# Two-layer CIN recommendation tower in raw Bass: ordering of the transposed Gram buffer on ScalarE and of the id staging before the GpSimd gathers

A Trainium2 kernel in raw Bass, reviewed for correctness before it was run.

## The reference

~~~python
import numpy as np
import jax
import jax.numpy as jnp
def _softmax(x, axis=-1):
    return jax.nn.softmax(x, axis=axis)
def _gelu(x):
    return jax.nn.gelu(x, approximate=True)
def _silu(x):
    return jax.nn.silu(x)
def _sigmoid(x):
    return jax.nn.sigmoid(x)
def _layernorm(x, axis=-1, eps=1e-05):
    m = jnp.mean(x, axis=axis, keepdims=True)
    v = jnp.var(x, axis=axis, keepdims=True)
    return (x - m) / jnp.sqrt(v + eps)
def _scatter_add(tgt, idx, src, axis=0):
    return tgt.at[idx].add(src)
def _segment_sum(src, seg, n):
    return jax.ops.segment_sum(src, seg, n)
kernel_name = 'mk_dlrm_tower_d1_rec_r8_ec3b63'
def setup_inputs(seed: int=0):
    np.random.seed(seed)
    _w = jnp.asarray
    def _rec_inputs():
        import jax
        import jax.numpy as jnp
        _tk = jax.random.key(seed)
        dense_ctx = jax.random.normal(jax.random.fold_in(_tk, 190), (2048, 16), jnp.float32)
        ids = jnp.stack([jax.random.randint(jax.random.fold_in(_tk, 200 + f), (2048,), 0, v, jnp.int32) for f, v in enumerate([125000, 12500, 1250, 125000, 12500, 12500, 125000, 12500, 1000, 125000, 1250, 12500, 125000, 1250, 12500, 12500, 1250, 12500, 12500, 1250, 1000, 125000, 1250, 12500, 12500, 1000, 1250, 125000, 12500, 1000, 12500, 1000, 1250, 12500, 12500, 1250, 125000, 1250, 12500])], axis=1)
        tbl_0 = 0.05 * jax.random.normal(jax.random.fold_in(_tk, 500 + 0), (125000, 16), jnp.float32)
        tbl_1 = 0.05 * jax.random.normal(jax.random.fold_in(_tk, 500 + 1), (12500, 16), jnp.float32)
        tbl_2 = 0.05 * jax.random.normal(jax.random.fold_in(_tk, 500 + 2), (1250, 16), jnp.float32)
        tbl_3 = 0.05 * jax.random.normal(jax.random.fold_in(_tk, 500 + 3), (125000, 16), jnp.float32)
        tbl_4 = 0.05 * jax.random.normal(jax.random.fold_in(_tk, 500 + 4), (12500, 16), jnp.float32)
        tbl_5 = 0.05 * jax.random.normal(jax.random.fold_in(_tk, 500 + 5), (12500, 16), jnp.float32)
        tbl_6 = 0.05 * jax.random.normal(jax.random.fold_in(_tk, 500 + 6), (125000, 16), jnp.float32)
        tbl_7 = 0.05 * jax.random.normal(jax.random.fold_in(_tk, 500 + 7), (12500, 16), jnp.float32)
        tbl_8 = 0.05 * jax.random.normal(jax.random.fold_in(_tk, 500 + 8), (1000, 16), jnp.float32)
        tbl_9 = 0.05 * jax.random.normal(jax.random.fold_in(_tk, 500 + 9), (125000, 16), jnp.float32)
        tbl_10 = 0.05 * jax.random.normal(jax.random.fold_in(_tk, 500 + 10), (1250, 16), jnp.float32)
        tbl_11 = 0.05 * jax.random.normal(jax.random.fold_in(_tk, 500 + 11), (12500, 16), jnp.float32)
        tbl_12 = 0.05 * jax.random.normal(jax.random.fold_in(_tk, 500 + 12), (125000, 16), jnp.float32)
        tbl_13 = 0.05 * jax.random.normal(jax.random.fold_in(_tk, 500 + 13), (1250, 16), jnp.float32)
        tbl_14 = 0.05 * jax.random.normal(jax.random.fold_in(_tk, 500 + 14), (12500, 16), jnp.float32)
        tbl_15 = 0.05 * jax.random.normal(jax.random.fold_in(_tk, 500 + 15), (12500, 16), jnp.float32)
        tbl_16 = 0.05 * jax.random.normal(jax.random.fold_in(_tk, 500 + 16), (1250, 16), jnp.float32)
        tbl_17 = 0.05 * jax.random.normal(jax.random.fold_in(_tk, 500 + 17), (12500, 16), jnp.float32)
        tbl_18 = 0.05 * jax.random.normal(jax.random.fold_in(_tk, 500 + 18), (12500, 16), jnp.float32)
        tbl_19 = 0.05 * jax.random.normal(jax.random.fold_in(_tk, 500 + 19), (1250, 16), jnp.float32)
        tbl_20 = 0.05 * jax.random.normal(jax.random.fold_in(_tk, 500 + 20), (1000, 16), jnp.float32)
        tbl_21 = 0.05 * jax.random.normal(jax.random.fold_in(_tk, 500 + 21), (125000, 16), jnp.float32)
        tbl_22 = 0.05 * jax.random.normal(jax.random.fold_in(_tk, 500 + 22), (1250, 16), jnp.float32)
        tbl_23 = 0.05 * jax.random.normal(jax.random.fold_in(_tk, 500 + 23), (12500, 16), jnp.float32)
        tbl_24 = 0.05 * jax.random.normal(jax.random.fold_in(_tk, 500 + 24), (12500, 16), jnp.float32)
        tbl_25 = 0.05 * jax.random.normal(jax.random.fold_in(_tk, 500 + 25), (1000, 16), jnp.float32)
        tbl_26 = 0.05 * jax.random.normal(jax.random.fold_in(_tk, 500 + 26), (1250, 16), jnp.float32)
        tbl_27 = 0.05 * jax.random.normal(jax.random.fold_in(_tk, 500 + 27), (125000, 16), jnp.float32)
        tbl_28 = 0.05 * jax.random.normal(jax.random.fold_in(_tk, 500 + 28), (12500, 16), jnp.float32)
        tbl_29 = 0.05 * jax.random.normal(jax.random.fold_in(_tk, 500 + 29), (1000, 16), jnp.float32)
        tbl_30 = 0.05 * jax.random.normal(jax.random.fold_in(_tk, 500 + 30), (12500, 16), jnp.float32)
        tbl_31 = 0.05 * jax.random.normal(jax.random.fold_in(_tk, 500 + 31), (1000, 16), jnp.float32)
        tbl_32 = 0.05 * jax.random.normal(jax.random.fold_in(_tk, 500 + 32), (1250, 16), jnp.float32)
        tbl_33 = 0.05 * jax.random.normal(jax.random.fold_in(_tk, 500 + 33), (12500, 16), jnp.float32)
        tbl_34 = 0.05 * jax.random.normal(jax.random.fold_in(_tk, 500 + 34), (12500, 16), jnp.float32)
        tbl_35 = 0.05 * jax.random.normal(jax.random.fold_in(_tk, 500 + 35), (1250, 16), jnp.float32)
        tbl_36 = 0.05 * jax.random.normal(jax.random.fold_in(_tk, 500 + 36), (125000, 16), jnp.float32)
        tbl_37 = 0.05 * jax.random.normal(jax.random.fold_in(_tk, 500 + 37), (1250, 16), jnp.float32)
        tbl_38 = 0.05 * jax.random.normal(jax.random.fold_in(_tk, 500 + 38), (12500, 16), jnp.float32)
        _rk = jax.random.fold_in(_tk, 7)
        W_top1 = 0.0606339 * jax.random.normal(jax.random.fold_in(_tk, 801), (272, 512), jnp.float32)
        W_top2 = 0.0441942 * jax.random.normal(jax.random.fold_in(_tk, 802), (512, 256), jnp.float32)
        W_top3 = 0.0625 * jax.random.normal(jax.random.fold_in(_tk, 803), (256, 1), jnp.float32)
        b_top1 = jnp.zeros((512,), jnp.float32)
        b_top2 = jnp.zeros((256,), jnp.float32)
        return (dense_ctx, ids, tbl_0, tbl_1, tbl_2, tbl_3, tbl_4, tbl_5, tbl_6, tbl_7, tbl_8, tbl_9, tbl_10, tbl_11, tbl_12, tbl_13, tbl_14, tbl_15, tbl_16, tbl_17, tbl_18, tbl_19, tbl_20, tbl_21, tbl_22, tbl_23, tbl_24, tbl_25, tbl_26, tbl_27, tbl_28, tbl_29, tbl_30, tbl_31, tbl_32, tbl_33, tbl_34, tbl_35, tbl_36, tbl_37, tbl_38, W_top1, b_top1, W_top2, b_top2, W_top3)
    dense_ctx, ids, tbl_0, tbl_1, tbl_2, tbl_3, tbl_4, tbl_5, tbl_6, tbl_7, tbl_8, tbl_9, tbl_10, tbl_11, tbl_12, tbl_13, tbl_14, tbl_15, tbl_16, tbl_17, tbl_18, tbl_19, tbl_20, tbl_21, tbl_22, tbl_23, tbl_24, tbl_25, tbl_26, tbl_27, tbl_28, tbl_29, tbl_30, tbl_31, tbl_32, tbl_33, tbl_34, tbl_35, tbl_36, tbl_37, tbl_38, W_top1, b_top1, W_top2, b_top2, W_top3 = _rec_inputs()
    def _L0_rec_setup():
        import jax, jax.numpy as jnp
        import numpy as np
        B, M0, D = (256, 39, 16)
        CIN_SIZE = [128, 128]
        def _cin(inputs, weights):
            X0 = inputs
            Xi = inputs
            res = []
            for W in weights:
                mi = Xi.shape[1]
                z = jnp.einsum('bmd,bnd->bdmn', X0, Xi)
                z = z.reshape(z.shape[0], z.shape[1], M0 * mi)
                Xi = jnp.einsum('bdp,po->bod', z, W)
                res.append(Xi)
            res = jnp.concatenate(res, axis=1)
            return jnp.sum(res, axis=-1)
        key = jax.random.key(seed)
        k1, k2, k3 = jax.random.split(key, 3)
        inputs = jax.random.normal(k1, (B, M0, D), dtype=jnp.float32)
        W0 = jax.random.normal(k2, (M0 * M0, CIN_SIZE[0]), dtype=jnp.float32) * 0.05
        W1 = jax.random.normal(k3, (M0 * CIN_SIZE[0], CIN_SIZE[1]), dtype=jnp.float32) * 0.05
        return {'inputs': inputs, 'W0': W0, 'W1': W1}
    _L0_rec_all = _L0_rec_setup()
    _L0_rec_in = {k: v for k, v in _L0_rec_all.items() if k in ('W0', 'W1')}
    del _L0_rec_all
    return {'dense_ctx': dense_ctx, 'ids': ids, 'tbl_0': tbl_0, 'tbl_1': tbl_1, 'tbl_2': tbl_2, 'tbl_3': tbl_3, 'tbl_4': tbl_4, 'tbl_5': tbl_5, 'tbl_6': tbl_6, 'tbl_7': tbl_7, 'tbl_8': tbl_8, 'tbl_9': tbl_9, 'tbl_10': tbl_10, 'tbl_11': tbl_11, 'tbl_12': tbl_12, 'tbl_13': tbl_13, 'tbl_14': tbl_14, 'tbl_15': tbl_15, 'tbl_16': tbl_16, 'tbl_17': tbl_17, 'tbl_18': tbl_18, 'tbl_19': tbl_19, 'tbl_20': tbl_20, 'tbl_21': tbl_21, 'tbl_22': tbl_22, 'tbl_23': tbl_23, 'tbl_24': tbl_24, 'tbl_25': tbl_25, 'tbl_26': tbl_26, 'tbl_27': tbl_27, 'tbl_28': tbl_28, 'tbl_29': tbl_29, 'tbl_30': tbl_30, 'tbl_31': tbl_31, 'tbl_32': tbl_32, 'tbl_33': tbl_33, 'tbl_34': tbl_34, 'tbl_35': tbl_35, 'tbl_36': tbl_36, 'tbl_37': tbl_37, 'tbl_38': tbl_38, 'W_top1': W_top1, 'b_top1': b_top1, 'W_top2': W_top2, 'b_top2': b_top2, 'W_top3': W_top3, 'L0_rec_W0': _L0_rec_in['W0'], 'L0_rec_W1': _L0_rec_in['W1']}
def reference(dense_ctx, ids, tbl_0, tbl_1, tbl_2, tbl_3, tbl_4, tbl_5, tbl_6, tbl_7, tbl_8, tbl_9, tbl_10, tbl_11, tbl_12, tbl_13, tbl_14, tbl_15, tbl_16, tbl_17, tbl_18, tbl_19, tbl_20, tbl_21, tbl_22, tbl_23, tbl_24, tbl_25, tbl_26, tbl_27, tbl_28, tbl_29, tbl_30, tbl_31, tbl_32, tbl_33, tbl_34, tbl_35, tbl_36, tbl_37, tbl_38, W_top1, b_top1, W_top2, b_top2, W_top3, L0_rec_W0, L0_rec_W1):
    import jax
    import jax.numpy as jnp
    def _L0_rec_ref(inputs, W0, W1):
        import jax, jax.numpy as jnp
        import numpy as np
        B, M0, D = (256, 39, 16)
        CIN_SIZE = [128, 128]
        def _cin(inputs, weights):
            X0 = inputs
            Xi = inputs
            res = []
            for W in weights:
                mi = Xi.shape[1]
                z = jnp.einsum('bmd,bnd->bdmn', X0, Xi)
                z = z.reshape(z.shape[0], z.shape[1], M0 * mi)
                Xi = jnp.einsum('bdp,po->bod', z, W)
                res.append(Xi)
            res = jnp.concatenate(res, axis=1)
            return jnp.sum(res, axis=-1)
        return _cin(inputs, [W0, W1])
    e = jnp.stack([tbl_0[ids[:, 0]], tbl_1[ids[:, 1]], tbl_2[ids[:, 2]], tbl_3[ids[:, 3]], tbl_4[ids[:, 4]], tbl_5[ids[:, 5]], tbl_6[ids[:, 6]], tbl_7[ids[:, 7]], tbl_8[ids[:, 8]], tbl_9[ids[:, 9]], tbl_10[ids[:, 10]], tbl_11[ids[:, 11]], tbl_12[ids[:, 12]], tbl_13[ids[:, 13]], tbl_14[ids[:, 14]], tbl_15[ids[:, 15]], tbl_16[ids[:, 16]], tbl_17[ids[:, 17]], tbl_18[ids[:, 18]], tbl_19[ids[:, 19]], tbl_20[ids[:, 20]], tbl_21[ids[:, 21]], tbl_22[ids[:, 22]], tbl_23[ids[:, 23]], tbl_24[ids[:, 24]], tbl_25[ids[:, 25]], tbl_26[ids[:, 26]], tbl_27[ids[:, 27]], tbl_28[ids[:, 28]], tbl_29[ids[:, 29]], tbl_30[ids[:, 30]], tbl_31[ids[:, 31]], tbl_32[ids[:, 32]], tbl_33[ids[:, 33]], tbl_34[ids[:, 34]], tbl_35[ids[:, 35]], tbl_36[ids[:, 36]], tbl_37[ids[:, 37]], tbl_38[ids[:, 38]]], axis=1)
    z = _L0_rec_ref(e, L0_rec_W0, L0_rec_W1)
    z = z.reshape(z.shape[0], -1)
    h = jnp.concatenate([z, dense_ctx], axis=1)
    h = jnp.maximum(h @ W_top1 + b_top1, 0.0)
    h = jnp.maximum(h @ W_top2 + b_top2, 0.0)
    y = h @ W_top3
    return y
_drawn_inputs = setup_inputs
def setup_inputs(seed=0):
    import zlib
    import numpy as np
    out = dict(_drawn_inputs(seed))
    spreads = {'b_top1': (0.0, 0.1), 'b_top2': (0.0, 0.1)}
    factors = {'tbl_0': 4.756,
     'tbl_1': 5.219,
     'tbl_2': 4.546,
     'tbl_3': 4.908,
     'tbl_4': 4.951,
     'tbl_5': 5.202,
     'tbl_6': 4.857,
     'tbl_7': 4.769,
     'tbl_8': 5.018,
     'tbl_9': 4.456,
     'tbl_10': 5.062,
     'tbl_11': 4.931,
     'tbl_12': 4.478,
     'tbl_13': 4.342,
     'tbl_14': 4.657,
     'tbl_15': 4.834,
     'tbl_16': 5.192,
     'tbl_17': 4.833,
     'tbl_18': 4.999,
     'tbl_19': 5.133,
     'tbl_20': 4.864,
     'tbl_21': 4.894,
     'tbl_22': 4.651,
     'tbl_23': 4.649,
     'tbl_24': 4.668,
     'tbl_25': 4.448,
     'tbl_26': 5.012,
     'tbl_27': 4.999,
     'tbl_28': 4.881,
     'tbl_29': 4.755,
     'tbl_30': 4.918,
     'tbl_31': 4.565,
     'tbl_32': 5.003,
     'tbl_33': 4.999,
     'tbl_34': 4.623,
     'tbl_35': 4.825,
     'tbl_36': 4.726,
     'tbl_37': 4.898,
     'tbl_38': 5.058,
     'L0_rec_W1': 5.348}
    for name, (base, spread) in spreads.items():
        noise = np.random.default_rng([zlib.crc32(name.encode()), seed]).standard_normal(out[name].shape)
        drawn = base * np.exp(spread * noise) if base else spread * noise
        out[name] = jnp.asarray(drawn.astype(out[name].dtype))
    for name, factor in factors.items():
        out[name] = (out[name] * factor).astype(out[name].dtype)
    return out
~~~

## The kernel before

This version failed with a data race:

~~~text
RaceCondition: Single-core race (core 0)
WRITE(gt) without proper synchronization with prior op READ(gt) which is Activation instruction #777, but this WRITE is only synchronized with Activation instructions through #776.
Prior Instruction I-4039 : ACT TensorCopy wait:S[h1_summed]>=14 out=[dt.float32@r1_set:[[128, 128], [1, 128]]] in=[dt.float32@gt_set+4992:[[5120, 128], [1, 128]]]  update:S[r1_copied]++1
Current Instruction I-4041 : ACT TensorCopy wait:S[g_summed]>=241 out=[dt.float32@gt_set:[[5120, 128], [128, 40], [1, 8]]] in=[dt.float32@gps0_set:[[512, 128], [1, 40], [40, 8]]]  update:S[g_even]++1
~~~

~~~python
from contextlib import ExitStack
import concourse.bass as bass
from concourse import mybir
F32 = mybir.dt.float32
F32R = mybir.dt.float32r
I32 = mybir.dt.int32
ALU = mybir.AluOpType
ACT = mybir.ActivationFunctionType
P = 128
BATCH, FIELDS, D = 2048, 39, 16
CH = 128
TILES = BATCH // P
QUARTERS = 4
DQ = D // QUARTERS
COLS = DQ * P
SHIFTS = (FIELDS + 1) // 2
PAIRS = SHIFTS * FIELDS
CHUNKS = PAIRS // P
REST = PAIRS - CHUNKS * P
RROWS = 32
ZROW = CHUNKS * P + 3 * RROWS
EXT = FIELDS + SHIFTS - 1
GB = P // D
GROUPS = P // GB
MX = FIELDS + 1
ZBANKS = 4
FILLS = CHUNKS + 1
H1, H2 = 512, 256
PRIOR = 3
FIRST_PAIR, LAST_PAIR = 2, TILES // 2
def dlrm_tower(nc, ids, dense_ctx, tables, w0_first, w0_second, w1, w_top1, b_top1, w_top2, b_top2, w_top3, y):
    with ExitStack() as ctx:
        def sb(name, shape, dt=F32):
            return ctx.enter_context(nc.sbuf_tensor(name, shape, dt))
        def bank(name):
            return ctx.enter_context(nc.psum_tensor(name, [P, 512], F32))
        def sem(name):
            return ctx.enter_context(nc.semaphore(name))
        ids_all = sb("ids_all", [P, TILES, FIELDS], I32)
        ids_tile = [sb(f"ids_tile{u}", [P, FIELDS], I32) for u in range(2)]
        emb = [sb(f"emb{u}", [P, FIELDS, D]) for u in range(2)]
        xext = [sb(f"xext{u}", [P, D, EXT]) for u in range(2)]
        prod = [sb(f"prod{u}", [P, DQ, ZROW]) for u in range(2)]
        zt = [sb(f"zt{u}", [P, CHUNKS, COLS]) for u in range(2)]
        ztrest = [sb(f"ztrest{u}", [3 * RROWS, COLS], F32R) for u in range(2)]
        x1t = sb("x1t", [P, P, D])
        x1 = sb("x1", [P, GROUPS, CH])
        xdiag = sb("xdiag", [P, GROUPS, GB, MX])
        gt = sb("gt", [P, MX, P])
        r1 = sb("r1", [P, P])
        r2 = sb("r2", [P, P])
        h1 = sb("h1", [P, H1 // P, P])
        h2 = sb("h2", [P, H2 // P, P])
        y_sb = sb("y_sb", [1, BATCH])
        w0 = sb("w0", [P, CHUNKS, CH])
        w0b = sb("w0b", [P, CHUNKS, CH])
        w0rest = sb("w0rest", [3 * RROWS, CH])
        w0restb = sb("w0restb", [3 * RROWS, CH])
        w0restr = sb("w0restr", [3 * RROWS, CH], F32R)
        w1_sb = sb("w1_sb", [P, FIELDS, CH])
        wt1 = sb("wt1", [P, 2, H1])
        wt1c = sb("wt1c", [D, H1])
        wt2 = sb("wt2", [P, H1 // P, H2])
        wt3 = sb("wt3", [P, H2 // P, 1])
        b1_sb = sb("b1_sb", [P, H1 // P])
        b2_sb = sb("b2_sb", [P, H2 // P])
        dense = sb("dense", [P, TILES, D])
        denset = sb("denset", [D, BATCH])
        ident = sb("ident", [P, P])
        xrows = nc.dram_tensor("xrows", [TILES, P, D, FIELDS], F32, kind="Internal").ap()
        zps = [bank(f"zps{k}") for k in range(ZBANKS)]
        x1ps = bank("x1ps")
        gps = [bank(f"gps{k}") for k in range(2)]
        mps = bank("mps")
        ids_in = sem("ids_in")
        ids_copied = sem("ids_copied")
        ident_made = sem("ident_made")
        diag_made = sem("diag_made")
        w0_in, w0b_in, rest_in = sem("w0_in"), sem("w0b_in"), sem("rest_in")
        w1_in, top_in, dense_in = sem("w1_in"), sem("top_in"), sem("dense_in")
        pads_made = sem("pads_made")
        w0_made = sem("w0_made")
        dense_turned, dense_copied = sem("dense_turned"), sem("dense_copied")
        emb_in = [sem(f"emb_in{u}") for u in range(2)]
        xext_made = sem("xext_made")
        rows_out = [sem(f"rows_out{u}") for u in range(2)]
        diag_in = [sem(f"diag_in{h}") for h in range(2)]
        prod_made = sem("prod_made")
        z_turned = sem("z_turned")
        zt_copied = sem("zt_copied")
        rest_split = sem("rest_split")
        x1_summed = sem("x1_summed")
        x1t_copied = sem("x1t_copied")
        x1_turned = sem("x1_turned")
        x1_copied = sem("x1_copied")
        g_summed = sem("g_summed")
        g_even, g_odd = sem("g_even"), sem("g_odd")
        r1_copied = sem("r1_copied")
        r2_summed, r2_copied = sem("r2_summed"), sem("r2_copied")
        h1_summed, h1_made = sem("h1_summed"), sem("h1_made")
        h2_summed, h2_made = sem("h2_summed"), sem("h2_made")
        y_summed, y_copied = sem("y_summed"), sem("y_copied")
        y_out = sem("y_out")
        def live(j, u, back):
            return not isinstance(j, int) or 0 <= 2 * j + u - back < TILES
        def wait(eng, semaphore, value):
            if not isinstance(value, int) or value > 0:
                eng.wait_ge(semaphore, value)
        def run(eng, step):
            for j in range(FIRST_PAIR):
                step(j, 0)
                step(j, 1)
            with eng.Fori(FIRST_PAIR, LAST_PAIR) as j:
                step(j, 0)
                step(j, 1)
            step(LAST_PAIR, 0)
            step(LAST_PAIR, 1)
            step(LAST_PAIR + 1, 0)
        block = ctx.enter_context(nc.Block())
        @block.sync
        def _(sp):
            sp.dma_start(ids_all[:], ids.rearrange("(t p) f -> p t f", p=P)).then_inc(ids_in, 16)
            sp.dma_start(w0[:], w0_first[0:CHUNKS * P, :].rearrange("(c k) n -> k c n", k=P)).then_inc(w0_in, 16)
            sp.dma_start(w0b[FIELDS:P, 0, :], w0_second[0:P - FIELDS, :]).then_inc(w0b_in, 16)
            sp.dma_start(w0b[:, 1:CHUNKS, :], w0_second[P - FIELDS:CHUNKS * P - FIELDS, :]
                         .rearrange("(c k) n -> k c n", k=P)).then_inc(w0b_in, 16)
            sp.wait_ge(pads_made, 3)
            for k in range(3):
                rows = slice(k * RROWS, k * RROWS + REST)
                sp.dma_start(w0rest[rows, :], w0_first[CHUNKS * P:PAIRS, :]).then_inc(rest_in, 16)
                sp.dma_start(w0restb[rows, :], w0_second[CHUNKS * P - FIELDS:PAIRS - FIELDS, :]).then_inc(rest_in, 16)
            sp.dma_start(dense[:], dense_ctx.rearrange("(t p) k -> p t k", p=P)).then_inc(dense_in, 16)
            sp.dma_start(wt1[:], w_top1[0:2 * CH, :].rearrange("(c k) n -> k c n", k=P)).then_inc(top_in, 16)
            sp.dma_start(wt1c[:], w_top1[2 * CH:2 * CH + D, :]).then_inc(top_in, 16)
            sp.dma_start(wt2[:], w_top2.rearrange("(c k) n -> k c n", k=P)).then_inc(top_in, 16)
            sp.dma_start(wt3[:].rearrange("k c n -> k (c n)"), w_top3).then_inc(top_in, 16)
            sp.dma_start(b1_sb[:], b_top1).then_inc(top_in, 16)
            sp.dma_start(b2_sb[:], b_top2).then_inc(top_in, 16)
            sp.dma_start(w1_sb[:], w1.rearrange("(m n) o -> n m o", m=FIELDS)).then_inc(w1_in, 16)
            sp.wait_ge(diag_made, 4)
            blocks = xrows.rearrange("t (g e) d m -> t e d g m", e=GB)
            def step(j, u):
                t = 2 * j + u
                if not live(j, u, 0):
                    return
                sp.wait_ge(xext_made, 2 * t + 2)
                sp.dma_start(xrows[bass.ds(t, 1), :, :, :].rearrange("t p d m -> (t p) d m"),
                             xext[u][:, :, 0:FIELDS]).then_inc(rows_out[u], 16)
                sp.wait_ge(rows_out[u], 16 * j + 16)
                for h in range(2):
                    if live(j, u, 1):
                        sp.wait_ge(g_summed, GROUPS * (t - 1) + (h + 1) * (GROUPS // 2))
                    half = slice(h * (GROUPS // 2), (h + 1) * (GROUPS // 2))
                    for e in range(GB):
                        sp.dma_start(xdiag[e * D:(e + 1) * D, half, e, 0:FIELDS],
                                     blocks[bass.ds(t, 1), e, :, half, :].rearrange("t d g m -> (t d) g m")
                                     ).then_inc(diag_in[h], 16)
            run(sp, step)
            sp.wait_ge(y_copied, TILES)
            sp.dma_start(y.rearrange("b o -> o b"), y_sb[:]).then_inc(y_out, 16)
            sp.wait_ge(y_out, 16)
        @block.gpsimd
        def _(pool):
            pool.memset(ident[:], 0.0).then_inc(ident_made, 1)
            pool.wait_ge(ident_made, 1)
            pool.affine_select(out=ident[:], in_=ident[:], compare_op=ALU.not_equal, fill=1.0, base=0,
                               pattern=[[-1, P]], channel_multiplier=1).then_inc(ident_made, 1)
            pool.wait_ge(ids_in, 16)
            def gather(t, u):
                pool.tensor_copy(ids_tile[u][:], ids_all[:, t, :]).then_inc(ids_copied, 1)
                pool.wait_ge(ids_copied, t + 1)
                for f in range(FIELDS):
                    pool.indirect_dma_start(emb[u][:, f, :], None, tables[f],
                                            bass.IndirectOffsetOnAxis(ap=ids_tile[u][:, f:f + 1], axis=0)
                                            ).then_inc(emb_in[u], 16)
            gather(0, 0)
            pool.memset(xdiag[:], 0.0).then_inc(diag_made, 1)
            pool.wait_ge(diag_made, 1)
            ones = xdiag[:, :, :, FIELDS]
            pool.memset(ones, 1.0).then_inc(diag_made, 1)
            pool.wait_ge(diag_made, 2)
            pool.affine_select(out=ones, in_=ones, compare_op=ALU.is_ge, fill=0.0, base=0,
                               pattern=[[0, GROUPS], [-D, GB]], channel_multiplier=1).then_inc(diag_made, 1)
            pool.wait_ge(diag_made, 3)
            pool.affine_select(out=ones, in_=ones, compare_op=ALU.is_ge, fill=0.0, base=D - 1,
                               pattern=[[0, GROUPS], [D, GB]], channel_multiplier=-1).then_inc(diag_made, 1)
            gather(1, 1)
            with pool.Fori(1, TILES // 2) as j:
                for u in range(2):
                    t = 2 * j + u
                    pool.wait_ge(xext_made, 2 * (t - 1))
                    pool.tensor_copy(ids_tile[u][:], ids_all[:, bass.ds(t, 1), :]
                                     .rearrange("p t f -> p (t f)")).then_inc(ids_copied, 1)
                    pool.wait_ge(ids_in, 16)
                    pool.wait_ge(ids_copied, t + 1)
                    for f in range(FIELDS):
                        pool.indirect_dma_start(emb[u][:, f, :], None, tables[f],
                                                bass.IndirectOffsetOnAxis(ap=ids_tile[u][:, f:f + 1], axis=0)
                                                ).then_inc(emb_in[u], 16)
        @block.tensor
        def _(pe):
            pe.wait_ge(ident_made, 2)
            pe.wait_ge(dense_in, 16)
            for k in range(4):
                if k >= 2:
                    pe.wait_ge(dense_copied, k - 1)
                for a in range(4):
                    last = pe.transpose(gps[k % 2][0:D, a * P:(a + 1) * P], dense[:, 4 * k + a, :], ident[:])
                last.then_inc(dense_turned, 1)
            pe.wait_ge(dense_copied, 4)
            pe.wait_ge(w0_made, 4)
            pe.wait_ge(w1_in, 16)
            pe.wait_ge(top_in, 16 * 6)
            def turn_products(t, i, q):
                z = prod[q % 2]
                pe.wait_ge(prod_made, i + 1)
                for c in range(FILLS):
                    n = FILLS * q + c
                    wait(pe, zt_copied, FILLS * i + c + 1 - ZBANKS)
                    if (c + FILLS - ZBANKS) % FILLS == FILLS - 1:
                        wait(pe, rest_split, i)
                    out = zps[n % ZBANKS]
                    for d in range(DQ):
                        if c < CHUNKS:
                            last = pe.transpose(out[:, d * P:(d + 1) * P], z[:, d, c * P:(c + 1) * P], ident[:])
                        else:
                            last = pe.transpose(out[0:3 * RROWS, d * P:(d + 1) * P], z[:, d, CHUNKS * P:ZROW], ident[:])
                    last.then_inc(z_turned, 1)
            def layer1(i, q):
                pe.wait_ge(zt_copied, FILLS * (i + 1))
                pe.wait_ge(rest_split, i + 1)
                wait(pe, x1t_copied, i)
                for c in range(CHUNKS):
                    pe.matmul(x1ps[:], w0[:, c, :], zt[q % 2][:, c, :], start=(c == 0), stop=False)
                pe.matmul(x1ps[:], w0restr[:], ztrest[q % 2][:], start=False, stop=True).then_inc(x1_summed, 1)
            def turn_x1(t):
                pe.wait_ge(x1t_copied, QUARTERS * (t + 1))
                for k in range(4):
                    if k < 2:
                        wait(pe, g_even if k == 0 else g_odd, 8 * t)
                    else:
                        pe.wait_ge(x1_copied, 4 * t + k - 1)
                    for a in range(4):
                        g = 4 * k + a
                        group = x1t[:, g * GB:(g + 1) * GB, :].rearrange("n b d -> n (b d)")
                        last = pe.transpose(gps[k % 2][:, a * CH:(a + 1) * CH], group, ident[:])
                    last.then_inc(x1_turned, 1)
            def sum_g(t, r):
                for g in range(4 * r, 4 * r + 4):
                    if g % 4 == 0:
                        pe.wait_ge(x1_copied, 4 * t + g // 4 + 1)
                    if g % 8 == 0:
                        pe.wait_ge(diag_in[g // 8], 16 * GB * (t + 1))
                    if g < 2:
                        pe.wait_ge(x1_copied, 4 * t + 3 + g)
                    elif g % 2 == 0:
                        pe.wait_ge(g_even, 8 * t + g // 2)
                    else:
                        pe.wait_ge(g_odd, 8 * t + g // 2)
                    pe.matmul(gps[g % 2][:, 0:GB * MX], x1[:, g, :], xdiag[:, g, :, :].rearrange("p b m -> p (b m)"),
                              start=True, stop=True).then_inc(g_summed, 1)
            def layer2(t):
                pe.wait_ge(g_even, 8 * (t + 1))
                pe.wait_ge(g_odd, 8 * (t + 1))
                wait(pe, y_copied, t)
                for m in range(FIELDS):
                    last = pe.matmul(mps[:, 0:P], w1_sb[:, m, :], gt[:, m, :], start=(m == 0), stop=(m == FIELDS - 1))
                last.then_inc(r2_summed, 1)
            def top1(t):
                pe.wait_ge(r1_copied, t + 1)
                pe.wait_ge(r2_copied, t + 1)
                for k in range(H1 // P):
                    cols = slice(k * P, (k + 1) * P)
                    pe.matmul(mps[:, cols], wt1[:, 0, cols], r1[:], start=True, stop=False)
                    pe.matmul(mps[:, cols], wt1[:, 1, cols], r2[:], start=False, stop=False)
                    last = pe.matmul(mps[:, cols], wt1c[:, cols], denset[:, bass.ds(t * P, P)], start=False, stop=True)
                last.then_inc(h1_summed, 1)
            def top2(t):
                pe.wait_ge(h1_made, (H1 // P) * (t + 1))
                for k in range(H2 // P):
                    cols = slice(k * P, (k + 1) * P)
                    for c in range(H1 // P):
                        last = pe.matmul(mps[:, cols], wt2[:, c, cols], h1[:, c, :], start=(c == 0),
                                         stop=(c == H1 // P - 1))
                last.then_inc(h2_summed, 1)
            def top3(t):
                pe.wait_ge(h2_made, (H2 // P) * (t + 1))
                for c in range(H2 // P):
                    last = pe.matmul(mps[0:1, 0:P], wt3[:, c, :], h2[:, c, :], start=(c == 0), stop=(c == H2 // P - 1))
                last.then_inc(y_summed, 1)
            def step(j, u):
                t = 2 * j + u
                for q in range(QUARTERS):
                    i = QUARTERS * t + q
                    if live(j, u, 0):
                        turn_products(t, i, q)
                    if live(j, u, 0 if q else 1):
                        layer1(i - 1, (q - 1) % QUARTERS)
                    if q == 0:
                        if live(j, u, 3):
                            top3(t - 3)
                        if live(j, u, 2):
                            sum_g(t - 2, 3)
                    if q == 1:
                        if live(j, u, 2):
                            layer2(t - 2)
                        if live(j, u, 1):
                            turn_x1(t - 1)
                    if q == 2 and live(j, u, 2):
                        top1(t - 2)
                    if q == 3 and live(j, u, 2):
                        top2(t - 2)
                    if q > 0 and live(j, u, 1):
                        sum_g(t - 1, q - 1)
            run(pe, step)
        @block.scalar
        def _(act):
            def lay_out(j, u):
                t = 2 * j + u
                act.wait_ge(emb_in[u], 16 * FIELDS * (j + 1))
                wait(act, prod_made, QUARTERS * (t - 1))
                wait(act, rows_out[u], 16 * j)
                turned = emb[u][:].rearrange("b m d -> b d m")
                act.copy(xext[u][:, :, 0:FIELDS], turned).then_inc(xext_made, 1)
                act.copy(xext[u][:, :, FIELDS:EXT], turned[:, :, 0:EXT - FIELDS]).then_inc(xext_made, 1)
            def copy_g(t, r):
                for g in range(4 * r, 4 * r + 4, 2):
                    act.wait_ge(g_summed, GROUPS * t + g + 1)
                    act.copy(gt[:, :, g * GB:(g + 1) * GB],
                             gps[g % 2][:, 0:GB * MX].rearrange("n (b m) -> n m b", b=GB)).then_inc(g_even, 1)
            def step(j, u):
                t = 2 * j + u
                for q in range(QUARTERS):
                    i = QUARTERS * t + q
                    if q == 1 and live(j, u, 2):
                        act.wait_ge(g_odd, 8 * (t - 1))
                        wait(act, g_even, 8 * (t - 1))
                        wait(act, h1_summed, t - 2)
                        act.copy(r1[:], gt[:, FIELDS, :]).then_inc(r1_copied, 1)
                    if live(j, u, 0):
                        for c in range(FILLS):
                            act.wait_ge(z_turned, FILLS * i + c + 1)
                            if c == 0:
                                wait(act, x1_summed, i - 1)
                            src = zps[(FILLS * q + c) % ZBANKS]
                            if c < CHUNKS:
                                act.copy(zt[q % 2][:, c, :], src[:]).then_inc(zt_copied, 1)
                            else:
                                act.copy(ztrest[q % 2][:], src[0:3 * RROWS, :]).then_inc(zt_copied, 1)
                    if live(j, u, 0 if q else 1):
                        act.wait_ge(x1_summed, i)
                        if q == 1:
                            wait(act, x1_turned, 4 * t)
                        k = (q - 1) % QUARTERS
                        act.copy(x1t[:, :, k * DQ:(k + 1) * DQ].rearrange("n b d -> n d b"),
                                 x1ps[:].rearrange("n (d b) -> n d b", d=DQ)
                                 ).then_inc(x1t_copied, 1)
                    if q == 2 and live(j, u, 2):
                        act.wait_ge(h1_summed, t - 1)
                        for k in range(H1 // P):
                            act.activation(h1[:, k, :], mps[:, k * P:(k + 1) * P], ACT.Relu,
                                           bias=b1_sb[:, k:k + 1]).then_inc(h1_made, 1)
                    if q == 3 and live(j, u, 2):
                        act.wait_ge(h2_summed, t - 1)
                        for k in range(H2 // P):
                            act.activation(h2[:, k, :], mps[:, k * P:(k + 1) * P], ACT.Relu,
                                           bias=b2_sb[:, k:k + 1]).then_inc(h2_made, 1)
                    if q == 0:
                        if live(j, u, 3):
                            act.wait_ge(y_summed, t - 2)
                            act.copy(y_sb[:, bass.ds((t - 3) * P, P)], mps[0:1, 0:P]).then_inc(y_copied, 1)
                        if live(j, u, 2):
                            copy_g(t - 2, 3)
                    elif live(j, u, 1):
                        copy_g(t - 1, q - 1)
                    if q == 2 and live(j, u, -1):
                        lay_out(j + u, 1 - u)
            act.wait_ge(top_in, 16 * 6)
            lay_out(0, 0)
            for j in range(FIRST_PAIR):
                step(j, 0)
                step(j, 1)
            with act.Fori(FIRST_PAIR, LAST_PAIR - 1) as j:
                step(j, 0)
                step(j, 1)
            for j in range(LAST_PAIR - 1, LAST_PAIR + 1):
                step(j, 0)
                step(j, 1)
            step(LAST_PAIR + 1, 0)
        @block.vector
        def _(dve):
            for u in range(2):
                for k in range(3):
                    first = CHUNKS * P + k * RROWS
                    dve.memset(prod[u][:, :, first + REST:first + RROWS], 0.0)
            dve.memset(w0b[0:FIELDS, 0, :], 0.0).then_inc(pads_made, 1)
            dve.memset(w0rest[:], 0.0).then_inc(pads_made, 1)
            dve.memset(w0restb[:], 0.0).then_inc(pads_made, 1)
            dve.wait_ge(w0_in, 16)
            dve.wait_ge(w0b_in, 32)
            dve.wait_ge(pads_made, 3)
            dve.tensor_tensor(w0[:], w0[:], w0b[:], ALU.add).then_inc(w0_made, 1)
            dve.wait_ge(rest_in, 16 * 6)
            dve.tensor_tensor(w0rest[:], w0rest[:], w0restb[:], ALU.add).then_inc(w0_made, 1)
            dve.wait_ge(w0_made, 2)
            dve.tensor_copy(w0restr[:], w0rest[:]).then_inc(w0_made, 1)
            dve.wait_ge(w0_made, 3)
            low = slice(2 * RROWS, 3 * RROWS)
            dve.tensor_tensor(w0restr[low, :], w0rest[low, :], w0restr[low, :], ALU.subtract).then_inc(w0_made, 1)
            for k in range(4):
                dve.wait_ge(dense_turned, k + 1)
                dve.tensor_copy(denset[:, k * 512:(k + 1) * 512], gps[k % 2][0:D, :]).then_inc(dense_copied, 1)
            def products(t, i, q, u):
                dve.wait_ge(xext_made, 2 * t + 2)
                wait(dve, z_turned, FILLS * (i - 1))
                x = xext[u][:, q * DQ:(q + 1) * DQ, 0:FIELDS]
                row, dstep = x.ap[0], x.ap[1]
                fixed = bass.AP(x.tensor, x.offset, [row, dstep, [0, SHIFTS], [1, FIELDS]])
                shifted = bass.AP(x.tensor, x.offset, [row, dstep, [1, SHIFTS], [1, FIELDS]])
                out = prod[q % 2][:, :, 0:PAIRS].rearrange("b d (s m) -> b d s m", s=SHIFTS)
                dve.tensor_tensor(out, fixed, shifted, ALU.mult)
                x = xext[u][:, q * DQ:(q + 1) * DQ, FIELDS - REST:FIELDS]
                fixed = bass.AP(x.tensor, x.offset, [row, dstep, [0, 2], [1, REST]])
                shifted = bass.AP(x.tensor, x.offset + SHIFTS - 1, [row, dstep, [0, 2], [1, REST]])
                out = prod[q % 2][:, :, CHUNKS * P + RROWS:ZROW].rearrange("b d (k r) -> b d k r", k=2)[:, :, :, 0:REST]
                dve.tensor_tensor(out, fixed, shifted, ALU.mult).then_inc(prod_made, 1)
            def copy_g(t, r):
                for g in range(4 * r + 1, 4 * r + 4, 2):
                    dve.wait_ge(g_summed, GROUPS * t + g + 1)
                    if g == 1:
                        wait(dve, r1_copied, t)
                    dve.tensor_copy(gt[:, :, g * GB:(g + 1) * GB],
                                    gps[g % 2][:, 0:GB * MX].rearrange("n (b m) -> n m b", b=GB)).then_inc(g_odd, 1)
            def step(j, u):
                t = 2 * j + u
                for q in range(QUARTERS):
                    i = QUARTERS * t + q
                    if q < QUARTERS - 1 and live(j, u, 0):
                        products(t, i + 1, q + 1, u)
                    if q == QUARTERS - 1 and live(j, u, -1):
                        products(t + 1, i + 1, 0, 1 - u)
                    if live(j, u, 0):
                        dve.wait_ge(zt_copied, FILLS * (i + 1))
                        low = slice(RROWS, 2 * RROWS)
                        rest = ztrest[q % 2]
                        dve.tensor_tensor(rest[low, :], zps[(FILLS * q + CHUNKS) % ZBANKS][low, :], rest[low, :],
                                          ALU.subtract).then_inc(rest_split, 1)
                    if q == 1:
                        if live(j, u, 2):
                            dve.wait_ge(r2_summed, t - 1)
                            dve.tensor_copy(r2[:], mps[:, 0:P]).then_inc(r2_copied, 1)
                        if live(j, u, 1):
                            for k in range(4):
                                dve.wait_ge(x1_turned, 4 * (t - 1) + k + 1)
                                dve.tensor_copy(x1[:, 4 * k:4 * k + 4, :].rearrange("p g n -> p (g n)"),
                                                gps[k % 2][:]).then_inc(x1_copied, 1)
                    if q == 0:
                        if live(j, u, 2):
                            copy_g(t - 2, 3)
                    elif live(j, u, 1):
                        copy_g(t - 1, q - 1)
            products(0, 0, 0, 0)
            for j in range(FIRST_PAIR):
                step(j, 0)
                step(j, 1)
            with dve.Fori(FIRST_PAIR, LAST_PAIR - 1) as j:
                step(j, 0)
                step(j, 1)
            for j in range(LAST_PAIR - 1, LAST_PAIR + 1):
                step(j, 0)
                step(j, 1)
            step(LAST_PAIR + 1, 0)
def kernel(**inputs):
    import numpy as np
    import concourse.bacc as bacc
    from concourse.bass_utils import run_bass_kernel_spmd
    nc = bacc.Bacc("TRN2", target_bir_lowering=False, num_devices=1)
    arrays = {}
    def given(name, array):
        array = np.ascontiguousarray(array)
        arrays[name] = array
        return nc.dram_tensor(name, array.shape, mybir.dt.from_np(array.dtype), kind="ExternalInput").ap()
    shift, field = np.divmod(np.arange(PAIRS), FIELDS)
    other = (field + shift) % FIELDS
    w0_rows = np.asarray(inputs["L0_rec_W0"])
    args = [
        given("ids_in_dram", inputs["ids"]),
        given("dense_in_dram", inputs["dense_ctx"]),
        [given(f"tbl_{f}_dram", inputs[f"tbl_{f}"]) for f in range(FIELDS)],
        given("w0_first_dram", w0_rows[field * FIELDS + other]),
        given("w0_second_dram", w0_rows[(other * FIELDS + field)[FIELDS:]]),
        given("w1_dram", inputs["L0_rec_W1"]),
        given("w_top1_dram", inputs["W_top1"]),
        given("b_top1_dram", np.asarray(inputs["b_top1"]).reshape(-1, P).T),
        given("w_top2_dram", inputs["W_top2"]),
        given("b_top2_dram", np.asarray(inputs["b_top2"]).reshape(-1, P).T),
        given("w_top3_dram", np.asarray(inputs["W_top3"]).reshape(-1, P).T),
    ]
    y = nc.dram_tensor("y_dram", (BATCH, 1), F32, kind="ExternalOutput").ap()
    dlrm_tower(nc, *args, y)
    result = run_bass_kernel_spmd(nc, [arrays], core_ids=[0])
    return result.results[0]["y_dram"]
~~~

## The change

The version orders ScalarE's even-group writes into `gt` after its own read of the ones row into `r1`, using the `r1_copied` semaphore as VectorE already does for the odd groups. In the GpSimd gather loop it replaces a constant wait with a tiny multiply into `carrier`. That multiply takes the register-valued `ids_copied` wait, so the indirect DMAs behind it start with the ids in place.

~~~diff
--- before.py
+++ after.py
@@ -66,8 +66,9 @@
         b2_sb = sb("b2_sb", [P, H2 // P])
         dense = sb("dense", [P, TILES, D])
         denset = sb("denset", [D, BATCH])
         ident = sb("ident", [P, P])
+        carrier = sb("carrier", [1, 1])
         xrows = nc.dram_tensor("xrows", [TILES, P, D, FIELDS], F32, kind="Internal").ap()
         zps = [bank(f"zps{k}") for k in range(ZBANKS)]
         x1ps = bank("x1ps")
         gps = [bank(f"gps{k}") for k in range(2)]
@@ -190,10 +191,10 @@
                     t = 2 * j + u
                     pool.wait_ge(xext_made, 2 * (t - 1))
                     pool.tensor_copy(ids_tile[u][:], ids_all[:, bass.ds(t, 1), :]
                                      .rearrange("p t f -> p (t f)")).then_inc(ids_copied, 1)
-                    pool.wait_ge(ids_in, 16)
                     pool.wait_ge(ids_copied, t + 1)
+                    pool.tensor_tensor(carrier[:], ident[0:1, 0:1], ident[0:1, 0:1], ALU.mult)
                     for f in range(FIELDS):
                         pool.indirect_dma_start(emb[u][:, f, :], None, tables[f],
                                                 bass.IndirectOffsetOnAxis(ap=ids_tile[u][:, f:f + 1], axis=0)
                                                 ).then_inc(emb_in[u], 16)
@@ -325,8 +326,10 @@
                 act.copy(xext[u][:, :, FIELDS:EXT], turned[:, :, 0:EXT - FIELDS]).then_inc(xext_made, 1)
             def copy_g(t, r):
                 for g in range(4 * r, 4 * r + 4, 2):
                     act.wait_ge(g_summed, GROUPS * t + g + 1)
+                    if g == 0:
+                        wait(act, r1_copied, t)
                     act.copy(gt[:, :, g * GB:(g + 1) * GB],
                              gps[g % 2][:, 0:GB * MX].rearrange("n (b m) -> n m b", b=GB)).then_inc(g_even, 1)
             def step(j, u):
                 t = 2 * j + u
~~~

## The check

The check is the build for the chip, then a run in the instruction-level simulator with its race detector on. The run must end, and the outputs must be finite and agree with the reference within bounds. The ways it can end:

A. it passes
B. a data race: two accesses to the same memory (SBUF, PSUM or DRAM) that nothing orders, a PSUM bank conflict among them
C. a semaphore race: a wait that different increments can meet, or an increment or clear that is not ordered with a wait and can change what the wait sees
D. deadlock or hang: instructions wait on each other for ever, whether the build finds the cycle, the simulator stops, or the run times out
E. NaN or inf turns up in an output or on the way
F. wrong values: finite, but they differ from the reference by more than the check allows
G. a read of memory that was never written or still holds another tile's data, or an access out of bounds
H. the build refuses the kernel: no space, an operand or instruction that the hardware rules do not allow, or a check of the builder such as low-precision accumulation
I. the chip stops the program with an error

## The review, before the run

**`gt` on ScalarE (the reported race).** In step t, quarter 1, ACT runs `act.copy(r1[:], gt[:, FIELDS, :])` for tile t-2, then `copy_g(t - 1, 0)`. In live steps the z copies and the `x1_summed` wait between them closed the order through PE. At t=16 neither runs, so only `g_summed >= 241` stood between.

The new line is `if g == 0: wait(act, r1_copied, t)` with argument 15. `r1_copied` has reached 15 by then (tiles 0 to 14), so the wait covers exactly the offending read and can be met. The same count holds in every step: the argument is t-1 and t-1 copies precede it. At argument 0 the helper skips the wait. The later even groups follow in ACT order. VectorE has the matching wait at `g == 1`.

**`gt` against PE.** `layer2(14)` precedes `sum_g(15, 0)` in PE order, so `g_summed >= 241` covers its reads. The `g_even` and `g_odd` waits before `r1` cover write-after-write and the reads by `r1`.

**The drain, t=16 to 18, which the earlier run did not finish.**
- `gps`: `turn_x1(15)` waits for `g_even` and `g_odd` at 120, then `x1_copied` 61 and 62. `sum_g` g=0 and g=1 wait for 63 and 64; later groups wait for the copy two groups back. Safe.
- `mps`: `layer2(15)` needs `y_copied >= 15`, supplied in step 17 q=0. `top1`, `top2` and `top3` wait for `r2_copied`, `h1_made` and `h2_made`. Safe.
- `r1`: tile 15 waits for `h1_summed >= 15`, after `top1(14)`.
- `r2`: it waits for `r2_summed >= 16`, after `top1(14)` in PE order.
- `h1` and `h2`: rewritten after `h1_summed >= 16` and `h2_summed >= 16`, which follow `top2(14)` and `top3(14)`.
- `x1`: rewritten after `x1_turned`, which follows `sum_g(14, 3)`.
- `y_sb`: columns are disjoint, and SP waits for 16 copies.

Walking PE, ACT and DVE through these steps finds no cycle. PE `layer2(14)` feeds DVE `r2`, then DVE does the `x1` copies, and ACT `r1` needs only `g_odd` and `g_even` at 120 and `h1_summed >= 14`.

**GpSimd loop.** `ids_all` remains covered by the `ids_in` wait before the first gather. `carrier` is rewritten on each half-trip. Before each rewrite Pool waits for the `ids_copied` increment of a `tensor_copy` that follows the previous carrier write. The race report counts synchronisation "through" an instruction number, so that write is covered.

`ident` was written earlier on Pool and is covered the same way. The indirect DMAs read `ids_tile` after the carrier instruction, whose wait is for the staging copy. This is the place that deserves the least trust: the DMAs inherit the wait through Pool order instead of holding it. DMAs f=1 to 38 already relied on an earlier wait in the same stream.

`emb[u]` reuse is held by `xext_made >= 2*(t-1)`, reached only after ACT consumed the whole previous gather.

**Space and operands.** Tiles total about 188,828 bytes per partition including `carrier`, below the roughly 208 KiB that the Trainium skill's SBUF page calls usable. All eight PSUM banks are used, as before. A [1, 1] fp32 `tensor_tensor` on GpSimd touches only SBUF.

**Algebra.** Shifts 0 to 19 over 39 fields give 780 pairs, each unordered pair once. The `w0_second` offset of 39 skips the diagonal. The leftover twelve pairs start at shift 19, field 27, matching `FIELDS - REST`.

Rows [hi, lo, hi] of `ztrest` meet [hi, hi, lo] of `w0restr`, so only lo·lo is dropped. Pads are zeroed on both sides. The block-diagonal `xdiag` with its ones column yields both G and the layer-1 sum. The `w1` order (m n) agrees with the reference.

**Uninitialised reads.** `src[0:3 * RROWS, :]` stops at the written PSUM rows, and `prod` pads are memset before the first `prod_made`.

Chances: A 0.83, B 0.07, C 0.01, D 0.02, E 0.01, F 0.02, G 0.01, H 0.03, I 0.00.

Forecast: A

## The result

The version passed the check.

## Why

**The `gt` row read and the even-group writes.** The earlier run decides this place. Its current instruction waits `S[g_summed]>=241`, which is `GROUPS * t + g + 1` for t=15, g=0. Its prior instruction waits `S[h1_summed]>=14`, which is `wait(act, h1_summed, t - 2)` at step 16. So the `r1` copy of tile 14 was read against the first even-group write of tile 15.

In earlier steps an indirect path ordered the two. ACT's z copies of quarter 1 come after the `r1` copy, and `turn_products` waits on `zt_copied` before PE reaches `sum_g(t - 1, 0)`, so `g_summed` carried the order. At step 16 `live(j, u, 0)` is false, so those copies and the `x1_summed` wait are gone. What remained reached only the ACT copies of quarter 0, which fits "only synchronized with Activation instructions through #776", the instruction before the read.

The new `wait(act, r1_copied, t)` under `if g == 0:` asks for 15. Tiles 0 to 14 have then been copied into `r1`, so the fifteenth increment is the offending read itself. Later even groups follow in ACT order.

An argument of `t - 1` would have missed that read. An argument of `t + 1` would have asked for tile 15's copy, which stands in step 17 of the same engine's code, so ACT would have waited on itself. Neither was run.

**The drain.** The first report came at step 16, so what follows it had not been cleared before. The waits carry it:
- `wait(pe, y_copied, t)` holds `layer2(15)` until `mps` has been read for tile 14.
- `top1` waits for `r1_copied` and `r2_copied` at `t + 1`.
- `turn_x1` and `sum_g` wait on `g_even`, `g_odd` and `x1_copied` before reusing a `gps` bank.

**The gather loop.** `pool.wait_ge(ids_copied, t + 1)` now stands before the `carrier` multiply, and the indirect DMAs follow it on Pool. `ids_tile[u]` and `emb[u]` are reused only after `pool.wait_ge(xext_made, 2 * (t - 1))`. ACT raises that count only after all 39 gathers of tile t-2 have landed. Dropping the `ids_copied` wait would leave no semaphore wait between the staging copy and the gathers' read of the ids (not run).

**Counting semaphores over several DMAs.** `diag_in[h]` takes eight increments of 16 per tile. SP starts the next tile's eight only after `g_summed` shows the previous half consumed, which needed the full count. Increments of two tiles cannot mix.

**Split remainder.** The thirty-six useful rows hold hi, lo, hi of the products against hi, hi, lo of the weights, so the lo·lo product is left out. The pass shows this is within bounds.

**What is not settled.** Two edits were made together, and only the `r1_copied` wait answers the printed report. Tile 15's `g_summed` could not reach 241 before all sixteen tiles had been gathered. The old gather loop had therefore run to its end before the reported write. No run shows that the `carrier` multiply is needed, nor whether the old form would have drawn a later report.

## On a chip

The place left open is the gather: the indirect DMAs get the `ids_copied` order only by standing behind the `carrier` multiply on Pool. The Trainium skill's GPSIMD Engine Reference says consecutive Pool instructions are not a barrier between the Q7 cores, and asks for a wait on the producer's completion semaphore between them. The code has that wait between the staging copy and the multiply; nothing shown runs this ordering on a chip. The simulator's pass also gives no measured time or numerics on silicon.

## The review in hindsight

The forecast was right. The deciding step was turning the report's 241 into tile 15 and then counting `r1_copied`: "The new line is `if g == 0: wait(act, r1_copied, t)` with argument 15. `r1_copied` has reached 15 by then (tiles 0 to 14), so the wait covers exactly the offending read and can be met."

It also explained why only step 16 was exposed, since the z copies and the `x1_summed` wait vanish there. It then walked steps 16 to 18, which the earlier report had cut short, with the real semaphore values. That is what allowed a pass to be forecast, since a first race report says nothing about what lies behind it.

One piece of evidence went unused. The review named the gather loop as deserving the least trust, but did not note that the failing instruction already implied all sixteen tiles had been gathered under the old form. That would not have cleared the `carrier` variant, whose ordering still had to be read from the code.

## What to carry to other kernels

In a software pipeline with guarded stages, check each buffer's order again in the drain steps. An order that runs through a stage's semaphores disappears when that stage is no longer live. When a missing wait is added on the engine that alone raises the semaphore, count the increments that stand before it in that engine's code: one too few misses the access if the last of them is the access's own, one too many makes the engine wait on itself. After a first race report, walk all code behind it as unchecked.
